# A change to a kernel

A Trainium2 kernel in raw Bass for eight cores. Each change is traced through the code before it is run; then its result is given, and at the end why.

## The inputs

From the reference program:

~~~python
kernel_name = 'mk_prb_d1_jaxref_1024_7dd415'
def setup_inputs(seed: int = 0):
    np.random.seed(seed)
    _w = jnp.asarray
    def _L0_attn_setup():
        import jax, jax.numpy as jnp
        from jax import lax
        import numpy as np
        import math
        EMBED_DIM = 1024
        NUM_HEADS = 16
        REDUCTION = 2
        key = jax.random.key(seed)
        ks = jax.random.split(key, 11)
        B, N, C = (2, 4096, EMBED_DIM)
        s = 1.0 / math.sqrt(C)
        return {'x': jax.random.normal(ks[0], (B, N, C), jnp.float32), 'q_w': jax.random.normal(ks[1], (C, C), jnp.float32) * s, 'q_b': jax.random.normal(ks[2], (C,), jnp.float32) * s, 'k_w': jax.random.normal(ks[3], (C, C), jnp.float32) * s, 'k_b': jax.random.normal(ks[4], (C,), jnp.float32) * s, 'v_w': jax.random.normal(ks[5], (C, C), jnp.float32) * s, 'v_b': jax.random.normal(ks[6], (C,), jnp.float32) * s, 'conv_w': jax.random.normal(ks[7], (C, 1, 3), jnp.float32) * 0.5, 'conv_b': jax.random.normal(ks[8], (C,), jnp.float32) * 0.1, 'out_w': jax.random.normal(ks[9], (C, C), jnp.float32) * s, 'out_b': jax.random.normal(ks[10], (C,), jnp.float32) * s}
    _L0_attn_in = _L0_attn_setup()
    def _L0_ffn_setup():
        import jax, jax.numpy as jnp
        import numpy as np
        EPS = 1e-08
        def _ternary_linear(x, w):
            alpha = jnp.mean(jnp.abs(w))
            w_t = jnp.sign(w) * (jnp.abs(w) > 0.5 * alpha).astype(w.dtype)
            w_q = w + jax.lax.stop_gradient(w_t - w)
            d = x.shape[-1]
            rms = jnp.sqrt(jnp.sum(x * x, axis=-1, keepdims=True)) / jnp.sqrt(jnp.asarray(d, x.dtype))
            x_norm = x / (rms + EPS)
            return jnp.einsum('bsd,fd->bsf', x_norm, w_q)
        key = jax.random.key(seed)
        k1, k2, k3 = jax.random.split(key, 3)
        d_model, d_ff = (1024, 4096)
        B, S = (4, 4096)
        x = jax.random.normal(k1, (B, S, d_model), dtype=jnp.float32)
        w_up = jax.random.normal(k2, (d_ff, d_model), dtype=jnp.float32) * 0.02
        w_down = jax.random.normal(k3, (d_model, d_ff), dtype=jnp.float32) * 0.02
        return {'x': x, 'w_up': w_up, 'w_down': w_down}
    _L0_ffn_in = _L0_ffn_setup()
    _d = {
        "L0_attn_x": _L0_attn_in["x"],
        "L0_attn_q_w": _L0_attn_in["q_w"],
        "L0_attn_q_b": _L0_attn_in["q_b"],
        "L0_attn_k_w": _L0_attn_in["k_w"],
        "L0_attn_k_b": _L0_attn_in["k_b"],
        "L0_attn_v_w": _L0_attn_in["v_w"],
        "L0_attn_v_b": _L0_attn_in["v_b"],
        "L0_attn_conv_w": _L0_attn_in["conv_w"],
        "L0_attn_conv_b": _L0_attn_in["conv_b"],
        "L0_attn_out_w": _L0_attn_in["out_w"],
        "L0_attn_out_b": _L0_attn_in["out_b"],
        "L0_ffn_w_up": _L0_ffn_in["w_up"],
        "L0_ffn_w_down": _L0_ffn_in["w_down"],
    }
    _x0 = _d["L0_attn_x"]
    _d["L0_attn_x"] = jax.random.normal(jax.random.fold_in(jax.random.key(seed), 1), (2, 8192, 1024), dtype=_x0.dtype)
    del _x0
    return _d
~~~

## The kernel

This version passes the check below. Parts that the changes do not touch are left out, as marked.

~~~python
import numpy as np
import ml_dtypes
from contextlib import ExitStack
import concourse.bass as bass
import concourse.mybir as mybir
from concourse.bass_utils import run_bass_kernel_spmd
F32 = mybir.dt.float32
BF16 = mybir.dt.bfloat16
FP8 = mybir.dt.float8e4
AF = mybir.ActivationFunctionType
ALU = mybir.AluOpType
AX = mybir.AxisListType
S, NQ, D, H, F = 8192, 2048, 1024, 16, 4096
CKV, QTS = 512, 512
G = D // 128
FG = F // 128
KV = S // 2
KVG = KV // 128
NCH = KV // CKV
NQT = NQ // QTS
QSUB = QTS // 128
DH = D // H
SCALE = 1.0 / float(np.sqrt(DH))
NB = 4
UR = 128 * NB
NU = S // UR
NOWN = NQ // UR
NGR = NU // 2
UW = 640
NJ = CKV // 128
WT = 1024
NPT = 4
NTERN = 64
NBLK = G * NQT
VW = 192
KVW = KV + KVG * VW
NCYC = NBLK * KVG // 2
CPB = KVG // 2
BAT = 4
NBAT = FG // BAT
def w_tile(w, width, it):
    rows, cols = w.shape
    if cols >= width:
        r, c = divmod(it, cols // width)
        return (w[r * 128:(r + 1) * 128, c * width:(c + 1) * width],
                [[width, 128], [1, width]])
    rpt = 128 * (width // cols)
    return (w[it * rpt:(it + 1) * rpt, :].rearrange("(a p) c -> p a c", p=128),
            [[width, 128], [cols, rpt // 128], [1, cols]])
def wait_all(eng, pairs):
    for s, v in pairs:
        eng.wait_ge(s, v)
POS = (3, 1, 4, 2)
SUB = (1, 3, 0, 2)
FRONT = ([("Q", 0), ("Q", 1), ("K", 0), ("V", 0), ("Q", 2), ("Q", 3)]
         + [(k, n) for n in range(1, NGR) for k in ("K", "V")])
FIRST = {kn: 8 * i for i, kn in enumerate(FRONT)}
NACC = 8 * len(FRONT)
KST = {kn: 2 * i for i, kn in enumerate([kn for kn in FRONT if kn[0] != "V"])}
NKST = 2 * len(KST)
KUSE = "".join(2 * kn[0] for kn in KST)
NFRONT, NTB = 36, 3
JOB_AT = NFRONT * [-1]
_at = 1.0
for _j in range(NFRONT, 2 * NTERN):
    if 7 <= _at % (CPB * NQT) < 13:
        _at += 13 - _at % (CPB * NQT)
    JOB_AT.append(int(_at))
    _at += 1.6 if _j < NTERN + 8 else 1.2
UP_TILE = [(t % 8) * 4 + t // 8 for t in range(32)]
WORK = [("thr", 0, 0, 1), ("thr", 0, 1, 1), ("r1", 0, 0, NB)]
for _u in range(NOWN):
    WORK += [("up", _u, fc, G) for fc in range(FG)]
    WORK += [("dn0", _u, 0, FG - 1), ("ss", _u, 0, QSUB), ("dn", _u, 0, 1)]
    for _i in range(1, 8):
        if _i == 4 and _u + 1 < NOWN:
            WORK.append(("r1", _u + 1, 0, NB))
        WORK.append(("dn", _u, _i, FG))
GROUPS = [w[:3] for w in WORK if w[0] != "dn0"]
GR = {w: r for r, w in enumerate(GROUPS)}
def lay_out(rate):
    made, end, squares = [0] * NCYC, {}, {}
    wait_sq, pos, done, credit, burst = [], 0, 0, 0.0, {}
    for c in range(NCYC):
        for _ in range(1 if c % CPB < 3 or c < JOB_AT[-1] else 2):
            if wait_sq and wait_sq[0][0] <= c:
                squares[wait_sq.pop(0)[1:]] = c
        credit = min(credit + rate, rate + 1.0)
        left = burst.get(c, 12 if c % CPB == CPB - 1 else int(credit))
        while left and pos < len(WORK):
            kind, u, i, mm = WORK[pos]
            if kind == "thr":
                ready = JOB_AT[32 * i + 31] + 1
            elif kind == "r1":
                ready = 4
            elif kind == "up" and u == 0:
                ready = JOB_AT[NTERN + 8 * (i // 8) + 7] + 1
            elif kind == "dn0" and u == 0:
                ready = JOB_AT[-1] + 1
            elif kind == "ss":
                last = (u, FG - 1)
                ready = squares[last] + 1 if last in squares else NCYC
# ... lines 103 to 109 left out
            if done == mm:
                if kind != "dn0":
                    end[kind, u, i] = c
                if kind == "up" and i % BAT == BAT - 1:
                    burst[c + 2] = 22
                    wait_sq += [(c + 3, u, f) for f in range(i - BAT + 1, i + 1)]
# ... lines 116 to 118 left out
MADE, END, SQUARES = next(x for x in (lay_out(2.0 + 0.1 * k) for k in range(100)) if x)
LAST_UP = END["up", NOWN - 1, FG - 1]
def build_nc():
    nc = bass.Bass("TRN2", target_bir_lowering=False)
    def din(name, shape):
        return nc.dram_tensor(name, shape, F32, kind="ExternalInput")
    x_rot = din("x_rot", [S, D])
    x_halo = din("x_halo", [NOWN, D])
    qwT_in = din("qwT", [D, D]); q_b = din("q_b", [128, G])
    kwT_in = din("kwT", [D, D]); k_b = din("k_b", [128, G])
    vwT_in = din("vwT", [D, D]); v_b = din("v_b", [128, G])
    owT_in = din("owT", [D, D]); out_b = din("out_b", [1, D])
    conv_w = din("conv_w", [128, 3 * G]); conv_b = din("conv_b", [128, G])
    wupT_in = din("wupT", [D, F])
    wdnT_in = din("wdnT", [F, D])
    y = nc.dram_tensor("y", [NQ, D], F32, kind="ExternalOutput")
    ident_in = nc.dram_tensor("ident", [128, 128], BF16, kind="ExternalInput")
    xo_sc = nc.dram_tensor("xo_sc", [D, NQ], BF16)
    q_sc = nc.dram_tensor("q_sc", [D, NQ], BF16)
    kt_sc = nc.dram_tensor("kt_sc", [D, KV], BF16)
    vp_sc = nc.dram_tensor("vp_sc", [D, KVG * VW], BF16)
    at_sc = nc.dram_tensor("at_sc", [D, NQ], BF16)
    yp_sc = nc.dram_tensor("yp_sc", [NQ, D], F32)
    es = ExitStack()
    def sb(name, shape, dt, scope=es):
        return scope.enter_context(nc.sbuf_tensor(name, shape, dt))
    def sem(name):
        return es.enter_context(nc.semaphore(name))
    def sems(name, n):
        return [sem(f"{name}{i}") for i in range(n)]
    qb_sb = sb("qb_sb", [128, G], F32)
    kb_sb = sb("kb_sb", [128, G], F32)
    vb_sb = sb("vb_sb", [128, G], F32)
# ... lines 152 to 165 left out
    qwT = sb("qwT_sb", [128, G * D], BF16, scope_f)
    kwT = sb("kwT_sb", [128, G * D], BF16, scope_f)
    vwT = sb("vwT_sb", [128, G * D], BF16, scope_f)
    xnT = [sb(f"xnT{i}", [128, G * 2 * UW], BF16, scope_f) for i in range(2)]
    xdT = [sb(f"xdT{i}", [128, G * CKV], BF16, scope_f) for i in range(2)]
# ... lines 171 to 186 left out
    PTW = [sb(f"ptw{i}", [128, 1024], BF16) for i in range(NPT)]
# ... lines 188 to 210 left out
    pW3 = es.enter_context(nc.psum_tensor("pw3", [128, 1024], F32))
    pG, pH = pW3[:, 0:512], pW3[:, 512:1024]
    scope_t = ExitStack()
    pT = [scope_t.enter_context(nc.psum_tensor(f"pt{i}", [128, 1024], BF16))
          for i in range(2)]
    scope_t.close()
    pW = [es.enter_context(nc.psum_tensor(f"pw{i}", [128, 1024], F32))
# ... lines 218 to 222 left out
    pO = ps[0:4]
    d_w, d_small, d_x = sems("d_w", 4), sem("d_small"), sems("d_x", 3)
    d_x0, d_halo = sems("d_x0", NB), sem("d_halo")
    v_const, d_obc = sem("v_const"), sem("d_obc")
# ... lines 227 to 247 left out
    SMALL = 6 * 16
    def n_slot(n, slot, of=2):
        return (n - slot + of - 1) // of
    def stored(k):
        return ((d_qst if KUSE[k] == "Q" else d_kst)[k % 3], 16 * KUSE[k % 3:k + 1:3].count(KUSE[k]))
    front_end = ([(a_norm, NU * NB), (p_tp, NU * NB), (v_ev, NU * NB), (g_s3, NU), (a_tap, G * NGR),
                  (v_conv, G * NGR), (p_acc, NACC), (a_acc, NACC),
                  (d_xo[0], 32), (d_xo[1], 32)]
                 + [stored(k) for k in range(NKST - 3, NKST)]
                 + [(d_vst[i], 16 * n_slot(2 * NGR, i, 3)) for i in range(3)])
    def kept(blk):
        return CPB * (blk + 1) > LAST_UP
    STORED = [blk for blk in range(NBLK) if not kept(blk)]
    ATTN_IN = 16 * len({blk // NQT for blk in STORED})
    def dn_read(k):
        u, j = divmod(k, QSUB)
        return max(END["dn", u, 2 * j + 1], END["ss", u, 0] + 2)
    def job_tile(j):
        wi, it = divmod(j % NTERN, 32)
        return wi, UP_TILE[it] if j >= NTERN and wi == 0 else it
    w_pair = (wupT_in, wdnT_in)
    def sub_rows(t, u, a):
        return t[u * UR:(u + 1) * UR, :].rearrange("(p a) c -> p a c", a=NB)[:, a, :]
    def sp_program(e):
        for a in range(NB):
            e.dma_start(out=xbuf[0][:, a * D:(a + 1) * D], in_=sub_rows(x_rot, 0, a)).then_inc(d_x0[a], 16)
        e.dma_start(out=ident_sb[:, :], in_=ident_in[:, :]).then_inc(d_small, 16)
        e.dma_start(out=xh, in_=x_halo[:, :]).then_inc(d_halo, 16)
        for vec, t in ((conv_w, cw_sb), (conv_b, cb_sb), (q_b, qb_sb), (k_b, kb_sb), (v_b, vb_sb)):
            e.dma_start(out=t[:, :], in_=vec[:, :]).then_inc(d_small, 16)
        e.dma_start(out=xbuf[1][:, :],
                    in_=x_rot[UR:2 * UR, :].rearrange("(p a) c -> p (a c)", a=NB)).then_inc(d_x[1], 16)
        def own_rows(u):
            n, ul = divmod(u, 2)
            e.wait_ge(v_ev, NB * (u + 1))
            e.dma_start(out=xo_sc[0:D, u * UR:(u + 1) * UR].rearrange("(g p) c -> p g c", p=128),
                        in_=bass.AP(xnT[n % 2], ul * UW + 128, [[G * 2 * UW, 128], [2 * UW, G], [1, UR]])
                        ).then_inc(d_xo[n % 2], 16)
        for u in range(2, NU):
            if u == 2:
                e.wait_ge(a_hn, 1)
            else:
                e.wait_ge(a_norm, NB * (u - 2))
            e.dma_start(out=xbuf[u % 3][:, :],
                        in_=x_rot[u * UR:(u + 1) * UR, :].rearrange("(p a) c -> p (a c)", a=NB)
                        ).then_inc(d_x[u % 3], 16)
            if u in (3, 4):
                own_rows(u - 3)
            elif u == 6:
                own_rows(2)
                own_rows(3)
        def front_tile(j):
            b = j % 5
            if j >= 5:
                e.wait_ge(v_abs, j - 4)
            elif b < 3:
                e.wait_ge(a_norm, NB * 14)
            else:
                e.wait_ge(a_norm, NB * 15)
            src_w, ap = w_tile(wupT_in, WT, j) if j < 32 else w_tile(wdnT_in, WT, j - 32)
            e.dma_start(out=bass.AP(xbuf[1 if b < 3 else 2], (1, 2, 3, 0, 1)[b] * WT, [[NB * D, 128]] + ap[1:]),
                        in_=src_w).then_inc(d_fl[b], 16)
        for j in range(10):
            front_tile(j)
        e.wait_ge(p_tp, NU * NB)
# ... lines 313 to 315 left out
        for n in range(NGR):
            if n == 5:
                for j in range(10, 18):
                    front_tile(j)
            elif n == 6:
                for j in range(18, 26):
                    front_tile(j)
            elif n == 7:
                for j in range(26, NFRONT):
                    front_tile(j)
            e.wait_ge(*stored(KST["K", n]))
            e.dma_start(out=ktg[0][:, n * CKV:(n + 1) * CKV],
                        in_=kt_sc[0:128, n * CKV:(n + 1) * CKV]).then_inc(d_kv0[n], 16)
            for k in (2 * n, 2 * n + 1):
                e.wait_ge(d_vst[k % 3], 16 * (k // 3 + 1))
# ... lines 331 to 333 left out
        def pair(g):
            if g == 1:
                e.wait_ge(v_abs, NFRONT)
            else:
                e.wait_ge(p_av, (g - 1) * NQT * KVG)
            for src, t in ((kt_sc, ktg), (q_sc, qg), (vp_sc, vg)):
                e.dma_start(out=t[g % 2][:, :], in_=src[g * 128:(g + 1) * 128, :]).then_inc(d_kv[g % 2], 16)
        def weight_tile(j):
            k = j - NFRONT
            if k >= NTB:
                if j < NTERN + NTB:
                    e.wait_ge(v_abs, j - NTB + 1)
                else:
                    e.wait_ge(v_tern, j - NTB - NTERN + 1)
            wi, it = job_tile(j)
            src_w, ap = w_tile(w_pair[wi], WT, it)
            e.dma_start(out=bass.AP(twb[k % NTB], 0, ap), in_=src_w).then_inc(d_tl[k % NTB], 16)
        def unit_rows(u):
            if u >= 1:
                e.wait_ge(p_f, GR["up", u - 1, FG - 1] + 1)
            e.dma_start(out=bass.AP(xf, 0, [[G * QTS, 128], [QTS, G], [1, QTS]]),
                        in_=xo_sc[0:D, u * QTS:(u + 1) * QTS].rearrange("(g p) c -> p g c", p=128)
                        ).then_inc(d_xf, 16)
        def rows_of_x(k):
            u, j = divmod(k, QSUB)
            if k < 2:
                e.wait_ge(v_tern, NTERN)
            else:
                e.wait_ge(d_yp[k % 2], 16 * (k // 2))
            e.dma_start(out=xo[k % 2][:, :], in_=sub_rows(x_rot, u, SUB[j])).then_inc(d_xo2[k % 2], 16)
        unit_rows(0)
        e.dma_start(out=obc[:, :], in_=bass.AP(out_b, 0, [[0, 128], [1, D]])).then_inc(d_obc, 16)
        for c in range(NCYC):
            for j in range(NFRONT, 2 * NTERN):
                if JOB_AT[j] - 5 == c or (c == 0 and JOB_AT[j] < 5):
                    weight_tile(j)
            if c % (CPB * NQT) == 2 and c // (CPB * NQT) + 1 < G:
                pair(c // (CPB * NQT) + 1)
            for u in range(1, NOWN):
# ... lines 373 to 377 left out
            for k in range(2, NOWN * QSUB):
                if c == dn_read(k - 2) + 3:
                    rows_of_x(k)
            if c == LAST_UP + 2:
                e.wait_ge(p_f, GR["up", NOWN - 1, FG - 1] + 1)
                for i in range(2):
                    e.wait_ge(d_at[i], 16 * n_slot(len(STORED), i))
                for g in range(G):
                    w = QTS * sum(blk // NQT == g for blk in STORED)
                    if w:
                        e.dma_start(out=attnT[:, g * NQ:g * NQ + w],
                                    in_=at_sc[g * 128:(g + 1) * 128, 0:w]).then_inc(d_attn, 16)
        e.wait_ge(p_f, len(GROUPS))
        for k in range(NOWN * QSUB):
            e.wait_ge(d_yp[k % 2], 16 * (k // 2 + 1))
            if k >= 8:
                e.wait_ge(d_y[k % 8], 16)
            e.dma_start(out=yo[k % 8][:, :], in_=yp_sc[k * 128:(k + 1) * 128, :]).then_inc(d_yo[k % 8], 16)
        for i in range(8):
            e.wait_ge(d_y[i], 32)
    def pool_program(e):
        e.wait_ge(d_x0[NB - 1], 16)
        for h in range(2):
            e.dma_start(out=bass.AP(qwT, h * 512, [[G * D, 128], [D, G], [1, 512]]),
                        in_=qwT_in[:, h * 512:(h + 1) * 512].rearrange("(g p) c -> p g c", p=128)
                        ).then_inc(d_w[h], 16)
        e.wait_ge(d_x[1], 16)
        for i, (src, t) in enumerate(((kwT_in, kwT), (vwT_in, vwT))):
            e.dma_start(out=bass.AP(t, 0, [[G * D, 128], [D, G], [1, D]]),
                        in_=src[:, :].rearrange("(g p) c -> p g c", p=128)).then_inc(d_w[2 + i], 16)
        def shifted(u):
            n, ul = divmod(u, 2)
            e.wait_ge(v_ev, NB * (u + 1))
            e.tensor_copy(bass.AP(xnT[n % 2], ul * UW + 1, [[G * 2 * UW, 128], [2 * UW, G], [1, 127]]),
                          bass.AP(xnT[n % 2], ul * UW + 256, [[G * 2 * UW, 128], [2 * UW, G], [1, 127]]))
            if u % 4 == 0:
                e.wait_ge(v_halo, 1)
                last = bass.AP(halo_t, u // 4, [[G * NOWN, 128], [NOWN, G], [1, 1]])
            else:
                pn, pul = divmod(u - 1, 2)
                last = bass.AP(xnT[pn % 2], pul * UW + 256 + 127, [[G * 2 * UW, 128], [2 * UW, G], [1, 1]])
            e.tensor_copy(bass.AP(xnT[n % 2], ul * UW, [[G * 2 * UW, 128], [2 * UW, G], [1, 1]]),
                          last).then_inc(g_s3, 1)
        def store_fm(kn, dst, col, halves=range(2)):
            for h in halves:
                k = KST[kn] + h
                e.wait_ge(a_acc, FIRST[kn] + 4 * h + 4)
                e.dma_start(out=dst[h * 512:(h + 1) * 512, col:col + 512].rearrange("(g p) c -> p g c", p=128),
                            in_=kst[k % 3][:, :]).then_inc(d_kst[k % 3], 16)
        def store_rows(n):
            for h in range(2):
                k = 2 * n + h
                e.wait_ge(a_acc, FIRST["V", n] + 4 * h + 4)
                e.dma_start(out=bass.AP(vp_sc, (n * NJ + 2 * h) * VW,
                                        [[KVG * VW, 128], [128 * KVG * VW, G], [1, 2 * VW]]),
                            in_=vst[k % 3][:, :]).then_inc(d_vst[k % 3], 16)
        for u in range(4):
            shifted(u)
        store_fm(("K", 0), kt_sc, 0)
        shifted(4)
        shifted(5)
        store_rows(0)
        for n in range(1, NGR):
            for h in range(2):
                if 2 * n + 4 < NU:
                    shifted(2 * n + 4 + h)
                store_fm(("K", n), kt_sc, n * CKV, [h])
            store_rows(n)
        def plus_bias(k):
            e.wait_ge(d_xo2[k % 2], 16 * (k // 2 + 1))
            if k == 0:
                e.wait_ge(d_obc, 16)
            e.tensor_tensor(xo[k % 2][:, :], xo[k % 2][:, :], obc[:, :], ALU.add).then_inc(g_xo, 1)
        for c in range(NCYC + CPB):
            blk = c // CPB - 1
            if c % CPB == 4 and blk in STORED:
                g, qt = divmod(blk, NQT)
                e.wait_ge(v_att, blk + 1)
                e.dma_start(out=at_sc[g * 128:(g + 1) * 128, qt * QTS:(qt + 1) * QTS],
                            in_=atb[blk % 2][:, :]).then_inc(d_at[blk % 2], 16)
            if c == CPB * NQT * (G - 1) + 4:
                e.wait_ge(p_av, (G - 1) * NQT * KVG)
                e.dma_start(out=bass.AP(kvw, 0, [[2 * KVW, 128], [D, G], [1, D]]),
                            in_=owT_in[:, :].rearrange("(g p) c -> p g c", p=128)).then_inc(d_ow, 16)
            if c == JOB_AT[-1] + 3:
                plus_bias(0)
                plus_bias(1)
            for k in range(NOWN * QSUB):
                u, j = divmod(k, QSUB)
                if c == dn_read(k) + 2:
                    e.wait_ge(v_f, GR["dn", u, 2 * j + 1] + 1)
                    e.dma_start(out=yp_sc[k * 128:(k + 1) * 128, :], in_=xo[k % 2][:, :]).then_inc(d_yp[k % 2], 16)
                if k >= 2 and c == dn_read(k - 2) + 4:
                    plus_bias(k)
    def act_program(s):
        s.wait_ge(v_const, 1)
        def rstd(u):
            b = u % 3
            s.wait_ge(v_aggr, NB * (u + 1))
            s.activation(lnt[b][:, 0:NB], mv[b][:, 1:2 * NB:2], AF.Ln,
                         bias=epsln[:, 0:1], scale=1.0).then_inc(a_ln, 1)
            s.wait_ge(a_ln, u + 1)
            s.activation(lnt[b][:, NB:2 * NB], lnt[b][:, 0:NB], AF.Exp,
                         bias=0.0, scale=-0.5).then_inc(a_rs, 1)
            if u < NOWN:
                if u >= 1:
                    s.wait_ge(v_r1, 3 * u)
                s.activation(rmt[:, 0:NB], mv[b][:, 1:2 * NB:2], AF.Ln,
                             bias=tiny[:, 0:1], scale=1.0).then_inc(a_rms, 1)
                s.wait_ge(a_rms, 2 * u + 1)
                s.activation(rmt[:, NB:2 * NB], rmt[:, 0:NB], AF.Exp, bias=0.0, scale=0.5).then_inc(a_rms, 1)
        def norm_rows(u, a):
            if a == 0:
                s.wait_ge(v_nmr, u + 1)
                if u == 1:
                    s.wait_ge(p_ht, 1)
                if u >= 2:
                    s.wait_ge(p_tp, NB * (u - 1))
            s.activation(nbuf[u % 2][:, a * D:(a + 1) * D], xbuf[u % 3][:, a * D:(a + 1) * D],
                         AF.Identity, bias=lnt[u % 3][:, 2 * NB + a:2 * NB + a + 1],
                         scale=lnt[u % 3][:, NB + a:NB + a + 1]).then_inc(a_norm, 1)
        def left_tap(n, g):
            i = n * G + g
            if g == 0:
                s.wait_ge(g_s3, 2 * n + 2)
            if i >= 3:
                s.wait_ge(v_conv, i - 2)
            s.activation(cacc[i % 3][:, :],
                         bass.AP(xnT[n % 2], g * 2 * UW, [[G * 2 * UW, 128], [UW, 2], [1, 256]]),
                         AF.Identity, bias=cb_sb[:, g:g + 1], scale=cw_sb[:, g * 3:g * 3 + 1]).then_inc(a_tap, 1)
        def out_fm(kn, og, bias):
            r, k = FIRST[kn] + og, KST[kn] + og // 4
            s.wait_ge(p_acc, r + 1)
            if og % 4 == 0 and k >= 3:
                s.wait_ge(*stored(k - 3))
            s.activation(kst[k % 3][:, (og % 4) * 512:(og % 4) * 512 + 512], acc[r % 6][:, 0:512],
                         AF.Identity, bias=bias[:, og:og + 1], scale=1.0).then_inc(a_acc, 1)
        def store_queries(u, h):
            k = KST["Q", u] + h
            s.wait_ge(a_acc, FIRST["Q", u] + 4 * h + 4)
            s.dma_start(out=q_sc[h * 512:(h + 1) * 512, u * UR:(u + 1) * UR].rearrange("(g p) c -> p g c", p=128),
                        in_=kst[k % 3][:, :]).then_inc(d_qst[k % 3], 16)
        def out_rows(n, i):
            r, k = FIRST["V", n] + i, 2 * n + i // 4
            s.wait_ge(p_acc, r + 1)
            if i % 4 == 0 and k >= 3:
                s.wait_ge(d_vst[k % 3], 16 * (k // 3))
            jg, half = divmod(i, 2)
            s.activation(bass.AP(vst[k % 3], half * 8 * VW + (jg % 2) * VW,
                                 [[G * 2 * VW, 128], [2 * VW, 4], [128, 2], [1, 64]]),
                         acc[r % 6][:, 0:512].rearrange("p (g h c) -> p g h c", g=4, h=2),
                         AF.Identity, bias=0.0, scale=1.0).then_inc(a_acc, 1)
        rstd(0)
        for a in range(NB):
            norm_rows(0, a)
        s.wait_ge(v_hag, 1)
        s.activation(lnt[2][0:NOWN, 0:1], mv[2][0:NOWN, 1:2], AF.Ln,
                     bias=epsln[0:NOWN, 0:1], scale=1.0).then_inc(a_hln, 1)
        s.wait_ge(a_hln, 1)
        s.activation(lnt[2][0:NOWN, 1:2], lnt[2][0:NOWN, 0:1], AF.Exp, bias=0.0, scale=-0.5).then_inc(a_hrs, 1)
        s.wait_ge(v_hnm, 1)
        s.activation(nbuf[1][0:NOWN, 0:D], xh, AF.Identity,
                     bias=lnt[2][0:NOWN, 2:3], scale=lnt[2][0:NOWN, 1:2]).then_inc(a_hn, 1)
        rstd(1)
        for a in range(NB):
            norm_rows(1, a)
        s.wait_ge(d_small, SMALL)
        rstd(2)
        for i in range(G):
            out_fm(("Q", 0), i, qb_sb)
            if i < 4:
                norm_rows(2, i)
            else:
                left_tap(0, i - 4)
            if i % 4 == 3:
                store_queries(0, i // 4)
        rstd(3)
        for i in range(G):
            out_fm(("Q", 1), i, qb_sb)
            if i < 4:
                left_tap(0, 4 + i)
            else:
                norm_rows(3, i - 4)
            if i % 4 == 3:
                store_queries(1, i // 4)
        rstd(4)
        for i in range(G):
            out_fm(("K", 0), i, kb_sb)
            left_tap(1, i)
            if i % 2 == 0:
                norm_rows(4, i // 2)
        rstd(5)
        for i in range(G):
            out_rows(0, i)
            if i < 4:
                norm_rows(5, i)
        rstd(6)
        for u in (2, 3):
            for i in range(G):
                out_fm(("Q", u), i, qb_sb)
                if i < 4:
                    norm_rows(4 + u, i)
                if i % 4 == 3:
                    store_queries(u, i // 4)
            rstd(5 + u)
        for n in range(1, NGR):
            for i in range(G):
                out_fm(("K", n), i, kb_sb)
                if n + 1 < NGR:
                    left_tap(n + 1, i)
                if i >= 4 and 2 * n + 6 < NU:
                    norm_rows(2 * n + 6, i - 4)
            if 2 * n + 7 < NU:
                rstd(2 * n + 7)
            for i in range(G):
                out_rows(n, i)
                if i < 4 and 2 * n + 7 < NU:
                    norm_rows(2 * n + 7, i)
            if 2 * n + 8 < NU:
                rstd(2 * n + 8)
        def exps(n):
            s.wait_ge(p_qk, n + 1)
            if n >= NPT:
                s.wait_ge(p_av, n - NPT + 1)
            s.activation(PTW[n % NPT][:, :], pW[n % 2][:, :], AF.Exp, bias=0.0, scale=SCALE).then_inc(a_e, 1)
        def gelus(u, b):
            k = u * NBAT + b
            s.wait_ge(v_f, GR["up", u, b * BAT + BAT - 1] + 1)
            s.activation(hT[:, b * BAT * QTS:(b + 1) * BAT * QTS], stage[k % 2][:, :], AF.Gelu).then_inc(a_g, 1)
        def rms_of_hidden(u):
            s.wait_ge(v_f, GR["ss", u, 0] + 1)
            s.activation(r2t[:, QSUB:2 * QSUB], r2t[:, 0:QSUB], AF.Ln, bias=0.0, scale=1.0 / F).then_inc(a_l2, 1)
            s.wait_ge(a_l2, u + 1)
            s.activation(r2t[:, 2 * QSUB:3 * QSUB], r2t[:, QSUB:2 * QSUB], AF.Exp,
                         bias=0.0, scale=0.5).then_inc(a_e2, 1)
# ... lines 613 to 628 left out
    def dve_program(v):
        for t in vst:
            v.memset(bass.AP(t, 64, [[G * 2 * VW, 128], [VW, 2 * G], [1, 64]]), 1.0)
        v.memset(ones_bsq[:, :], 1.0)
        v.memset(ones_sq[:, :], 1.0)
        v.memset(tiny[:, :], 1e-30)
        v.memset(epsln[:, :], 1e-5).then_inc(v_const, 1)
        def stats(u, a):
            b = u % 3
            if a == 0:
                if u == 0:
                    v.wait_ge(v_const, 1)
                else:
                    v.wait_ge(d_x[b], 16 * (u // 3 + (1 if b else 0)))
                if u >= 3:
                    v.wait_ge(a_norm, NB * (u - 2))
                if u == 1:
                    v.wait_ge(v_hag, 1)
                if u == 2:
                    v.wait_ge(a_hn, 1)
            if u == 0:
                v.wait_ge(d_x0[a], 16)
            if NB * u + a >= 1:
                v.wait_ge(v_aggr, NB * u + a)
            v.bn_stats(stat[:, 0:6], xbuf[b][:, a * D:a * D + 512])
            v.bn_stats(stat[:, 6:12], xbuf[b][:, a * D + 512:a * D + 1024]).then_inc(v_stat, 1)
            v.wait_ge(v_stat, NB * u + a + 1)
            v.bn_aggr(mv[b][:, a * 2:a * 2 + 2], stat[:, :]).then_inc(v_aggr, 1)
        def shift(u):
            b = u % 3
            v.wait_ge(v_aggr, NB * (u + 1))
            v.wait_ge(a_rs, u + 1)
            v.scalar_tensor_tensor(lnt[b][:, 2 * NB:3 * NB], mv[b][:, 0:2 * NB:2], -1.0,
                                   lnt[b][:, NB:2 * NB], ALU.mult, ALU.mult).then_inc(v_nmr, 1)
            if u < NOWN:
                v.wait_ge(a_rms, 2 * u + 2)
                v.tensor_mul(rmt[:, 2 * NB:3 * NB], rmt[:, NB:2 * NB], lnt[b][:, NB:2 * NB]).then_inc(v_r1, 1)
                v.wait_ge(v_r1, 3 * u + 1)
                v.tensor_scalar(rmt[:, 3 * NB:4 * NB], rmt[:, 2 * NB:3 * NB], 1e-8, None,
                                ALU.add).then_inc(v_r1, 1)
                v.wait_ge(v_r1, 3 * u + 2)
                c = u * NB
                v.reciprocal(r1c[:, c:c + 2], rmt[:, 3 * NB + 1:4 * NB:2])
                v.reciprocal(r1c[:, c + 2:c + 4], rmt[:, 3 * NB:4 * NB:2]).then_inc(v_r1, 1)
        def evacuate(u, rows=range(NB)):
            n, ul = divmod(u, 2)
            for a in rows:
                v.wait_ge(p_tp, NB * u + a + 1)
                if a == 0 and ul == 0 and n >= 2:
                    v.wait_ge(v_conv, G * (n - 1))
                    v.wait_ge(g_s3, 2 * n - 1)
                    if n < 4:
                        v.wait_ge(p_acc, FIRST["Q", 2 * n - 3] + 8)
                        v.wait_ge(d_xo[n % 2], 32)
                v.tensor_copy(bass.AP(xnT[n % 2], ul * UW + POS[a] * 128, [[G * 2 * UW, 128], [2 * UW, G], [1, 128]]),
                              pT[(NB * u + a) % 2][:, 0:G * 128]).then_inc(v_ev, 1)
        def conv(n, g):
            i = n * G + g
            c = cacc[i % 3]
            def cols(off):
                return bass.AP(xnT[n % 2], g * 2 * UW + off, [[G * 2 * UW, 128], [UW, 2], [1, 256]])
            v.wait_ge(a_tap, i + 1)
            if i == 0:
                v.wait_ge(d_small, SMALL)
            v.scalar_tensor_tensor(c[:, :], cols(384), cw_sb[:, g * 3 + 1:g * 3 + 2], c[:, :],
                                   ALU.mult, ALU.add).then_inc(v_mid, 1)
            v.wait_ge(v_mid, i + 1)
            if g == 0 and n >= 2:
                v.wait_ge(p_acc, FIRST["V", n - 2] + 8)
            v.scalar_tensor_tensor(xdT[n % 2][:, g * CKV:(g + 1) * CKV], cols(128),
                                   cw_sb[:, g * 3 + 2:g * 3 + 3], c[:, :],
                                   ALU.mult, ALU.add).then_inc(v_conv, 1)
# ... lines 701 to 711 left out
                wi = j // 32
                v.wait_ge(v_abs, j + 1)
                v.reduce_sum(asum[:, NTERN + wi:NTERN + wi + 1], asum[:, 32 * wi:32 * (wi + 1)],
                             axis=AX.X).then_inc(v_asum, 1)
        for a in range(NB):
            stats(0, a)
        shift(0)
        v.wait_ge(d_halo, 16)
        v.wait_ge(v_aggr, NB)
        v.bn_stats(stat[0:NOWN, 0:6], xh[:, 0:512])
        v.bn_stats(stat[0:NOWN, 6:12], xh[:, 512:1024]).then_inc(v_hst, 1)
        v.wait_ge(v_hst, 1)
        v.bn_aggr(mv[2][0:NOWN, 0:2], stat[0:NOWN, :]).then_inc(v_hag, 1)
        v.wait_ge(a_hrs, 1)
        v.scalar_tensor_tensor(lnt[2][0:NOWN, 2:3], mv[2][0:NOWN, 0:1], -1.0, lnt[2][0:NOWN, 1:2],
                               ALU.mult, ALU.mult).then_inc(v_hnm, 1)
        evacuate(0)
        v.wait_ge(p_ht, 1)
        v.tensor_copy(halo_t[:, :], pT[0][:, 0:G * NOWN]).then_inc(v_halo, 1)
        for a in range(NB):
            stats(1, a)
        shift(1)
        evacuate(1)
        for a in range(NB):
            stats(2, a)
        shift(2)
        for g in range(G):
            conv(0, g)
            if g < 4:
                stats(3, g)
            if g == 4:
                shift(3)
        for a in range(NB):
            stats(4, a)
        shift(4)
        evacuate(2)
        evacuate(3)
        for g in range(G):
            conv(1, g)
            if g < 4:
                stats(5, g)
            if g == 4:
                shift(5)
        evacuate(4)
        for a in range(NB):
            stats(6, a)
        evacuate(5)
        shift(6)
        for u in (7, 8, 9):
            for a in range(NB):
                stats(u, a)
            if u < 9:
                shift(u)
        for n in range(1, NGR - 1):
            for g in range(G):
                if 2 * n + 4 < NU:
                    evacuate(2 * n + 4 + g // NB, [g % NB])
                conv(n + 1, g)
            if 2 * n + 7 < NU:
                shift(2 * n + 7)
            for u in (2 * n + 8, 2 * n + 9):
                if u < NU:
                    for a in range(NB):
                        stats(u, a)
            if 2 * n + 8 < NU:
                shift(2 * n + 8)
            if n >= 4:
                for j in range(*((0, 4), (4, 9), (9, NFRONT))[n - 4]):
                    abs_sum(j)
        wait_all(v, front_end)
        def ternary(j):
            k, jj = j - NFRONT, j - NTERN
            tile = twb[k % NTB]
            wi, it = job_tile(j)
            if wi == 0:
                c = (it // 4) * F + (it % 4) * WT
                dst = wup8[:, c:c + WT]
            else:
                dst = wdn8[:, it * WT:(it + 1) * WT]
            v.wait_ge(d_tl[k % NTB], 16 * (k // NTB + 1))
            if jj == 0:
                v.wait_ge(v_thr, 2)
# ... lines 794 to 799 left out
        def norm_copies(blk):
            v.wait_ge(p_av, (blk + 1) * KVG)
            if blk >= 1:
                v.wait_ge(v_num, blk)
                v.wait_ge(v_att, blk)
            v.tensor_copy(denb[0:64, :], pAV[0][64:128, 0:QTS])
            v.tensor_copy(rawb[0:64, :], pAV[0][0:64, 0:QTS]).then_inc(v_lo, 1)
            v.tensor_copy(denb[64:128, :], pAV[1][0:64, 0:QTS])
            v.tensor_copy(rawb[64:128, :], pAV[1][64:128, 0:QTS]).then_inc(v_hi, 1)
        def norm_half(blk, h):
            v.wait_ge(v_lo, blk + 1)
            v.wait_ge(v_hi, blk + 1)
            v.reciprocal(denb[:, h * 256:h * 256 + 256], denb[:, h * 256:h * 256 + 256]).then_inc(v_rcp, 1)
# ... lines 813 to 826 left out
        def diagonals(u):
            if u >= 1:
                v.wait_ge(p_f, GR["r1", u - 1, 0] + 1)
            for j in range(NB):
                ins = v.tensor_scalar(dg[:, j * 128:(j + 1) * 128], ident_sb[:, :],
                                      r1c[:, u * NB + j:u * NB + j + 1], None, ALU.mult)
            ins.then_inc(v_dg, 1)
        def scale_rows(u, gs):
            v.wait_ge(d_xf, 16 * (u + 1))
            v.wait_ge(v_f, GR["r1", u, 0] + 1)
            for g in gs:
                v.tensor_mul(xf[:, g * QTS:(g + 1) * QTS], xf[:, g * QTS:(g + 1) * QTS],
                             bcf[:, :]).then_inc(v_xf, 1)
# ... lines 840 to 853 left out
        def read_group(kind, u, i):
# ... lines 855 to 857 left out
            if kind == "thr":
                v.tensor_scalar(thr_t[i][:, :], bank[:, 0:1], 0.5 / (F * D), None, ALU.mult).then_inc(v_f, 1)
                v.wait_ge(v_f, r + 1)
                v.tensor_scalar(nthr_t[i][:, :], thr_t[i][:, :], -1.0, None, ALU.mult).then_inc(v_thr, 1)
            elif kind == "r1":
                if u >= 1:
                    v.wait_ge(v_xf, G * u)
                v.tensor_copy(bcf[:, :], bank[:, 0:QTS]).then_inc(v_f, 1)
            elif kind == "up":
                k = u * NBAT + i // BAT
                if k >= 2:
                    v.wait_ge(a_g, k - 1)
                v.tensor_copy(stage[k % 2][:, (i % BAT) * QTS:(i % BAT + 1) * QTS],
                              bank[:, 0:QTS]).then_inc(v_f, 1)
            elif kind == "ss":
                if u >= 1:
                    v.wait_ge(a_l2, u)
# ... lines 875 to 890 left out
        for c in range(NCYC):
            blk = c // CPB - 1
            if c % CPB < 2 and blk >= 0:
                norm_half(blk, c % CPB)
            elif c % CPB == 2 and blk >= 0:
                norm_out(blk)
            for j in range(2 * NTERN):
# ... lines 898 to 925 left out
    def pe_program(t):
        def halo_rows():
            t.wait_ge(a_hn, 1)
            t.wait_ge(v_ev, NB - 1)
            for g in range(G):
                ins = t.transpose(pT[0][:, g * NOWN:(g + 1) * NOWN], nbuf[1][0:NOWN, g * 128:(g + 1) * 128],
                                  ident_sb[0:NOWN, 0:NOWN])
            ins.then_inc(p_ht, 1)
        t.wait_ge(d_small, SMALL)
        def turn(u, rows=range(NB)):
            for a in rows:
                k = NB * u + a
                t.wait_ge(a_norm, k + 1)
                if k == NB:
                    t.wait_ge(v_halo, 1)
                if k >= 2:
                    t.wait_ge(v_ev, k - 1)
                for g in range(G):
                    ins = t.transpose(pT[k % 2][:, g * 128:(g + 1) * 128],
                                      nbuf[u % 2][:, a * D + g * 128:a * D + (g + 1) * 128], ident_sb[:, :])
                ins.then_inc(p_tp, 1)
        def free_acc(r):
            if r >= 6:
                t.wait_ge(a_acc, r - 5)
        def queries(u, cols=range(G)):
            n, ul = divmod(u, 2)
            t.wait_ge(v_ev, NB * (u + 1))
            for og in cols:
                if u == 0 and og % 4 == 0:
                    t.wait_ge(d_w[og // 4], 16)
                r = FIRST["Q", u] + og
                free_acc(r)
                for ic in range(G):
                    c = ic * 2 * UW + ul * UW + 128
                    ins = t.matmul(acc[r % 6][:, 0:512], qwT[:, ic * D + og * 128:ic * D + og * 128 + 128],
                                   xnT[n % 2][:, c:c + 512], start=(ic == 0), stop=(ic == G - 1))
                ins.then_inc(p_acc, 1)
        def keys(n):
            t.wait_ge(d_w[2], 16)
            for og in range(G):
                r = FIRST["K", n] + og
                free_acc(r)
                for ic in range(G):
                    if og == 0:
                        t.wait_ge(v_conv, n * G + ic + 1)
                    ins = t.matmul(acc[r % 6][:, 0:512], kwT[:, ic * D + og * 128:ic * D + og * 128 + 128],
                                   xdT[n % 2][:, ic * CKV:(ic + 1) * CKV], start=(ic == 0), stop=(ic == G - 1))
                ins.then_inc(p_acc, 1)
                if n >= 1 and 2 * n + 4 < NU:
                    turn(2 * n + 4 + og // NB, [og % NB])
        def value_rows(n):
            t.wait_ge(d_w[3], 16)
            for i in range(G):
                jg, half = divmod(i, 2)
                r = FIRST["V", n] + i
                free_acc(r)
                for ic in range(G):
                    c = ic * CKV + jg * 128
                    ins = t.matmul(acc[r % 6][:, 0:512], xdT[n % 2][:, c:c + 128],
                                   vwT[:, ic * D + half * 512:ic * D + half * 512 + 512],
                                   start=(ic == 0), stop=(ic == G - 1))
                ins.then_inc(p_acc, 1)
                if n == 0:
                    turn(4 + i // NB, [i % NB])
        for n in range(NGR):
            if n == 0:
                turn(0)
                halo_rows()
                queries(0, range(4))
                turn(1)
                queries(0, range(4, G))
                queries(1)
                turn(2)
                turn(3)
            if n == 1:
                queries(2)
                queries(3)
            keys(n)
            value_rows(n)
        def scores(n):
            blk, kc = divmod(n, KVG)
            g, qt = divmod(blk, NQT)
            col = qt * QTS
            k_tile, q_tile = ktg[g % 2], qg[g % 2]
            if kc == 0 and qt == 0:
                if g >= 1:
                    t.wait_ge(d_kv[g % 2], 48 * ((g + 1) // 2))
                else:
                    t.wait_ge(d_q0, 16)
            if blk == 0 and kc % NJ == 0:
                t.wait_ge(d_kv0[kc // NJ], 32)
            if n >= 2:
                t.wait_ge(a_e, n - 1)
            elif n == 0:
                t.wait_ge(v_ev, NU * NB)
            else:
                t.wait_ge(a_acc, NACC)
            t.matmul(pW[n % 2][:, 0:QTS], k_tile[0:64, kc * 128:(kc + 1) * 128],
                     q_tile[0:64, col:col + QTS], start=True, stop=True)
            t.matmul(pW[n % 2][:, 512:512 + QTS], k_tile[64:128, kc * 128:(kc + 1) * 128],
                     q_tile[64:128, col:col + QTS], start=True, stop=True).then_inc(p_qk, 1)
        def values(n, heads=range(2)):
            blk, kc = divmod(n, KVG)
            t.wait_ge(a_e, n + 1)
            c = kc * VW
            for hd in heads:
                if kc == 0 and blk >= 1:
                    t.wait_ge((v_lo, v_hi)[hd], blk)
                ins = t.matmul(pAV[hd][:, 0:QTS], vg[(blk // NQT) % 2][:, c + hd * 64:c + hd * 64 + 128],
                               PTW[n % NPT][:, hd * 512:hd * 512 + QTS], start=(kc == 0), stop=(kc == KVG - 1))
            if hd == 1:
                ins.then_inc(p_av, 1)
        def feed_forward():
            def bank(kind, u, i):
                r = GR[kind, u, i]
                if r >= 2:
                    t.wait_ge(v_f, r - 1)
                return pF[r % 2]
# ... lines 1044 to 1048 left out
            def spread_r1(u):
                t.wait_ge(v_dg, u + 1)
                b = bank("r1", u, 0)
                for j in range(NB):
                    ins = t.matmul(b[:, j * 128:(j + 1) * 128], ones_bsq[:, :], dg[:, j * 128:(j + 1) * 128],
                                   start=True, stop=True)
                    if j == NB - 1:
                        ins.then_inc(p_f, 1)
                    yield
            yield from spread_r1(0)
            for u in range(NOWN):
# ... lines 1060 to 1073 left out
                for i in range(8):
                    j, half = divmod(i, 2)
                    if i == 4 and u + 1 < NOWN:
                        yield from spread_r1(u + 1)
                    b = bank("dn", u, i)
                    for fc in range(FG):
                        if i == 0 and fc % BAT == 0:
                            t.wait_ge(a_g, u * NBAT + fc // BAT + 1)
                        if i == 0 and fc == FG - 1:
                            t.wait_ge(v_acc, FG * (u + 1))
                            bs = bank("ss", u, 0)
# ... lines 1085 to 1147 left out
def kernel(**inputs):
    x = np.ascontiguousarray(np.asarray(inputs["L0_attn_x"], dtype=np.float32))
    B = x.shape[0]
# ... lines 1151 to 1155 left out
    common = dict(
        qwT=flip("L0_attn_q_w"), q_b=by_row("L0_attn_q_b"),
        kwT=flip("L0_attn_k_w"), k_b=by_row("L0_attn_k_b"),
        vwT=flip("L0_attn_v_w"), v_b=by_row("L0_attn_v_b"),
        owT=flip("L0_attn_out_w"), out_b=f32c(inputs["L0_attn_out_b"]).reshape(1, D),
        conv_w=np.ascontiguousarray(
# ... lines 1162 to 1187 left out
~~~

## The check

Each version is built for the chip and then run in the instruction-level simulator with its race detector on. The run must end, and the outputs must be finite and agree with the reference within bounds. A version can fail by a data race, a semaphore race, a deadlock, NaN or inf, wrong values, a read of memory that it has not written, or a refusal by the build. The simulator fills memory that was never written with NaN and refuses most reads of bytes that still belong to an earlier tile. The race detector takes semaphore waits and drains, with what follows from them, as order. Queue order serves between TensorE's matmuls and transposes, except in the row-tile case below; on another engine it does not order a compute instruction's write after an earlier compute instruction's read, whatever the distance. It also counts as data races, when nothing orders them, two engines on one PSUM bank and 32-partition quadrant, reads included; two matmuls from different row tiles of one tiling mode into one bank and quadrant; and two Pool instructions in which different Q7 cores both read or both write the same 16 partitions, the cores being counted from each operand's start partition. A wait on an engine's compute instruction covers its earlier compute instructions. Most reads of SBUF or PSUM bytes last written under another tensor's name are refused, padding included.

## Change 1, to the kernel above

~~~diff
--- before.py
+++ after.py
@@ -52,7 +52,7 @@
         eng.wait_ge(s, v)
 POS = (3, 1, 4, 2)
 SUB = (1, 3, 0, 2)
-FRONT = ([("Q", 0), ("Q", 1), ("K", 0), ("V", 0), ("Q", 2), ("Q", 3)]
+FRONT = ([("Q", 0), ("Q", 1), ("K", 0), ("Q", 2), ("Q", 3), ("V", 0)]
          + [(k, n) for n in range(1, NGR) for k in ("K", "V")])
 FIRST = {kn: 8 * i for i, kn in enumerate(FRONT)}
 NACC = 8 * len(FRONT)
@@ -275,6 +275,7 @@
         e.dma_start(out=xh, in_=x_halo[:, :]).then_inc(d_halo, 16)
         for vec, t in ((conv_w, cw_sb), (conv_b, cb_sb), (q_b, qb_sb), (k_b, kb_sb), (v_b, vb_sb)):
             e.dma_start(out=t[:, :], in_=vec[:, :]).then_inc(d_small, 16)
+        e.wait_ge(d_w[0], 16)
         e.dma_start(out=xbuf[1][:, :],
                     in_=x_rot[UR:2 * UR, :].rearrange("(p a) c -> p (a c)", a=NB)).then_inc(d_x[1], 16)
         def own_rows(u):
@@ -286,6 +287,7 @@
         for u in range(2, NU):
             if u == 2:
                 e.wait_ge(a_hn, 1)
+                e.wait_ge(d_w[2], 16)
             else:
                 e.wait_ge(a_norm, NB * (u - 2))
             e.dma_start(out=xbuf[u % 3][:, :],
@@ -398,13 +400,13 @@
     def pool_program(e):
         e.wait_ge(d_x0[NB - 1], 16)
         for h in range(2):
+            if h == 1:
+                e.wait_ge(d_x[1], 16)
             e.dma_start(out=bass.AP(qwT, h * 512, [[G * D, 128], [D, G], [1, 512]]),
                         in_=qwT_in[:, h * 512:(h + 1) * 512].rearrange("(g p) c -> p g c", p=128)
                         ).then_inc(d_w[h], 16)
-        e.wait_ge(d_x[1], 16)
-        for i, (src, t) in enumerate(((kwT_in, kwT), (vwT_in, vwT))):
-            e.dma_start(out=bass.AP(t, 0, [[G * D, 128], [D, G], [1, D]]),
-                        in_=src[:, :].rearrange("(g p) c -> p g c", p=128)).then_inc(d_w[2 + i], 16)
+        e.dma_start(out=bass.AP(kwT, 0, [[G * D, 128], [D, G], [1, D]]),
+                    in_=kwT_in[:, :].rearrange("(g p) c -> p g c", p=128)).then_inc(d_w[2], 16)
         def shifted(u):
             n, ul = divmod(u, 2)
             e.wait_ge(v_ev, NB * (u + 1))
@@ -431,9 +433,15 @@
                 e.dma_start(out=bass.AP(vp_sc, (n * NJ + 2 * h) * VW,
                                         [[KVG * VW, 128], [128 * KVG * VW, G], [1, 2 * VW]]),
                             in_=vst[k % 3][:, :]).then_inc(d_vst[k % 3], 16)
-        for u in range(4):
-            shifted(u)
-        store_fm(("K", 0), kt_sc, 0)
+        shifted(0)
+        shifted(1)
+        e.wait_ge(d_x[0], 16)
+        e.dma_start(out=bass.AP(vwT, 0, [[G * D, 128], [D, G], [1, D]]),
+                    in_=vwT_in[:, :].rearrange("(g p) c -> p g c", p=128)).then_inc(d_w[3], 16)
+        store_fm(("K", 0), kt_sc, 0, [0])
+        shifted(2)
+        store_fm(("K", 0), kt_sc, 0, [1])
+        shifted(3)
         shifted(4)
         shifted(5)
         store_rows(0)
@@ -538,53 +546,64 @@
         s.wait_ge(v_hnm, 1)
         s.activation(nbuf[1][0:NOWN, 0:D], xh, AF.Identity,
                      bias=lnt[2][0:NOWN, 2:3], scale=lnt[2][0:NOWN, 1:2]).then_inc(a_hn, 1)
+        s.wait_ge(d_small, SMALL)
+        for i in range(4):
+            out_fm(("Q", 0), i, qb_sb)
+        store_queries(0, 0)
         rstd(1)
         for a in range(NB):
             norm_rows(1, a)
-        s.wait_ge(d_small, SMALL)
-        rstd(2)
+        for i in range(4, G):
+            out_fm(("Q", 0), i, qb_sb)
+        store_queries(0, 1)
         for i in range(G):
-            out_fm(("Q", 0), i, qb_sb)
             if i < 4:
-                norm_rows(2, i)
-            else:
-                left_tap(0, i - 4)
-            if i % 4 == 3:
-                store_queries(0, i // 4)
-        rstd(3)
-        for i in range(G):
+                left_tap(0, 2 * i)
+                left_tap(0, 2 * i + 1)
             out_fm(("Q", 1), i, qb_sb)
-            if i < 4:
-                left_tap(0, 4 + i)
-            else:
-                norm_rows(3, i - 4)
             if i % 4 == 3:
                 store_queries(1, i // 4)
-        rstd(4)
         for i in range(G):
             out_fm(("K", 0), i, kb_sb)
+            if i == 1:
+                rstd(2)
+            if 2 <= i < 6:
+                norm_rows(2, i - 2)
+        rstd(3)
+        for a in range(NB):
+            norm_rows(3, a)
+        for i in range(G):
+            out_fm(("Q", 2), i, qb_sb)
             left_tap(1, i)
-            if i % 2 == 0:
-                norm_rows(4, i // 2)
+            if i % 4 == 3:
+                store_queries(2, i // 4)
+        for i in range(G):
+            out_fm(("Q", 3), i, qb_sb)
+            if i == 2:
+                rstd(4)
+            if 3 <= i < 7:
+                norm_rows(4, i - 3)
+            if i % 4 == 3:
+                store_queries(3, i // 4)
         rstd(5)
         for i in range(G):
             out_rows(0, i)
             if i < 4:
                 norm_rows(5, i)
-        rstd(6)
-        for u in (2, 3):
-            for i in range(G):
-                out_fm(("Q", u), i, qb_sb)
-                if i < 4:
-                    norm_rows(4 + u, i)
-                if i % 4 == 3:
-                    store_queries(u, i // 4)
-            rstd(5 + u)
+            elif i == 4:
+                rstd(6)
+            if i >= 4:
+                norm_rows(6, i - 4)
+        rstd(7)
         for n in range(1, NGR):
             for i in range(G):
                 out_fm(("K", n), i, kb_sb)
                 if n + 1 < NGR:
                     left_tap(n + 1, i)
+                if n == 1 and i < 4:
+                    norm_rows(7, i)
+                if n == 1 and i == 4:
+                    rstd(8)
                 if i >= 4 and 2 * n + 6 < NU:
                     norm_rows(2 * n + 6, i - 4)
             if 2 * n + 7 < NU:
@@ -732,41 +751,40 @@
             stats(1, a)
         shift(1)
         evacuate(1)
-        for a in range(NB):
-            stats(2, a)
-        shift(2)
         for g in range(G):
             conv(0, g)
-            if g < 4:
-                stats(3, g)
-            if g == 4:
-                shift(3)
-        for a in range(NB):
-            stats(4, a)
-        shift(4)
+        for u in (2, 3):
+            for a in range(NB):
+                stats(u, a)
+            shift(u)
         evacuate(2)
         evacuate(3)
         for g in range(G):
             conv(1, g)
-            if g < 4:
-                stats(5, g)
-            if g == 4:
-                shift(5)
+            if g >= 4:
+                stats(4, g - 4)
+        shift(4)
+        for a in range(NB):
+            stats(5, a)
+        shift(5)
         evacuate(4)
         for a in range(NB):
             stats(6, a)
+        shift(6)
         evacuate(5)
-        shift(6)
-        for u in (7, 8, 9):
-            for a in range(NB):
-                stats(u, a)
-            if u < 9:
-                shift(u)
+        for a in range(NB):
+            stats(7, a)
+        shift(7)
         for n in range(1, NGR - 1):
             for g in range(G):
                 if 2 * n + 4 < NU:
                     evacuate(2 * n + 4 + g // NB, [g % NB])
                 conv(n + 1, g)
+                if n == 1 and g in (3, 7):
+                    for a in range(NB):
+                        stats(8 + g // 4, a)
+                if n == 1 and g == 3:
+                    shift(8)
             if 2 * n + 7 < NU:
                 shift(2 * n + 7)
             for u in (2 * n + 8, 2 * n + 9):
@@ -995,12 +1013,12 @@
                 turn(1)
                 queries(0, range(4, G))
                 queries(1)
+            keys(n)
+            if n == 0:
                 turn(2)
                 turn(3)
-            if n == 1:
                 queries(2)
                 queries(3)
-            keys(n)
             value_rows(n)
         def scores(n):
             blk, kc = divmod(n, KVG)
~~~

### Trace

1. Hunks in order.
 - `FRONT`: V0 moves behind Q2 and Q3. `FIRST` becomes Q0 0, Q1 8, K0 16, Q2 24, Q3 32, V0 40, K1 48. `KST`, `KUSE` skip V and stay the same.
 - SP: `d_w[0]` wait before the `xbuf[1]` load; `d_w[2]` wait before the u=2 load.
 - Pool: second qwT half behind `d_x[1]`; kwT follows; vwT moves behind `shifted(1)` and `d_x[0]` >= 16; K0 stores interleave with `shifted(2)`, `shifted(3)`.
 - ACT: Q0 split round unit 1; taps, `rstd`, `norm_rows` for units 2 to 8 move.
 - DVE: `stats`/`shift` of units 2 to 9 move among the convs.
 - PE: `keys(0)`, turns 2 and 3, Q2, Q3, then `value_rows(0)`.

2. Accumulator numbering. PE emits Q0, Q1, K0, Q2, Q3, V0, K1, and ACT drains in that same order, so `p_acc` and `a_acc` counts equal `FIRST + og + 1`. Banks: r=6 waits `a_acc` >= 1, r=24 >= 19, r=48 >= 43. Each wait names the drain of r-6, so the rotation over six banks holds.

3. Start-up cycle? SP waits `d_w[0]`; Pool issues that after `d_x0[3]`, which SP queued earlier. Pool's h=1 then waits `d_x[1]`, released by SP. SP at u=2 waits `d_w[2]`; kwT needs nothing beyond `d_x[1]`. The chain goes one way. `d_small` was queued before the new SP wait, and 6 transfers give 96.

4. Pool's `d_x[0]` >= 16: could unit 6's load meet it early? Unit 6 is issued after `a_norm` >= 16, hence after norm of unit 3, whose `stats(3,0)` waited `d_x[0]` >= 16 through `v_aggr`. Unit 3's increments have all arrived by then, so only they can meet 16. Likewise unit 4 on `d_x[1]` needs `a_norm` >= 8, which follows unit 1's landing.

5. ACT's first part. Out of Q0 0..3 needs `v_ev` 4 and `d_w[0]`. `evacuate(0)` on DVE precedes `stats(1)`, so PE can run. r=0..3 needs no free bank. `rstd(1)` waits `v_aggr` 8 and `v_r1` 3; `norm_rows(1)` waits `p_ht` 1, and PE's `halo_rows` precedes Q0. PE `turn(1)` follows; then Q0 4..7 needs `d_w[1]`. All producers stand ahead of the consumers.

6. Q1 and the first taps. `left_tap(0,0)` waits `g_s3` 2, from `shifted(0)`, `shifted(1)`, with `v_ev` 8 and `v_halo`. DVE is already at `conv(0,*)`. Tap 3 waits `v_conv` 1, tap 7 waits `v_conv` 5; the convs need taps 0 to 4. `keys(0)` waits `v_conv` ic+1. No cycle. `own_rows` at SP u=3, u=4 needs `v_ev` 4 and 8 only.

7. K0. `rstd(2)` follows `out_fm(K0,1)`, needing p_acc 18. `keys(0)` needs conv 0, completed on DVE before `stats(2)`, and no unit-2 data. `stats(2)` waits `d_x[2]` 16 and `a_hn`, so the halo's use of `mv[2]` and `lnt[2]` has ended; `rstd(2)` gets this through `v_aggr` 12. `shift(2)` waits `a_rs` 3 and `a_rms` 6, both given before `norm_rows(2)` asks for `v_nmr` 3. `nbuf[0]` is free at `p_tp` 4. `rstd(3)` after the loop needs `v_aggr` 16, `v_r1` 9: `shift(2)` then `stats(3)` give them.

8. Turns 2 and 3, queries 2. `turn(2)` k=8 waits `a_norm` 9, `v_ev` 7. `turn(3)` k=12 waits `v_ev` 11, from `evacuate(2)`, which stands behind `shift(3)`; that needs `a_rs` 4 and `a_rms` 8 from `rstd(3)`, given after K0. Q2 asks `v_ev` 12, Q3 16.

9. Staging slots. Q2's k=6 waits `stored(3)` = `d_qst[0]` 32; k=7 waits `stored(4)` = `d_kst[1]` 16; k=8 (Q3) waits `stored(5)` = `d_kst[2]` 16. Pool sends k=4 at `a_acc` 20 after `shifted(1)`, then `shifted(2)` at `v_ev` 12, then k=5 at `a_acc` 24. ACT has passed 24 before Q2, and `v_ev` 12 needs only ACT's units 2 and 3. `left_tap(1,0)` asks `g_s3` 4, so `shifted(3)` at `v_ev` 16, which DVE reaches before `conv(1)`. Closed.

10. Units 4 and 5. `stats(4)` sits in conv(1,4..7), whose taps are all in ACT's Q2 loop; `rstd(4)` is in Q3 at i=2, later. `norm_rows(4)` waits `v_nmr` 5 and `p_tp` 12. `rstd(5)` precedes `out_rows(0)`; `stats(5)` needs `a_norm` 12. In `value_rows(0)`, `turn(4)` k=18 waits `v_ev` 17: `evacuate(4)` follows `shift(5)`, released by `rstd(5)`. Its overwrite of `xnT[0]` waits `v_conv` 8, `g_s3` 3 (`shifted(2)` reads unit 1's edge), `p_acc` 16 and `d_xo[0]` 32: every reader is covered.

11. Unit 6 inside V0. `out_rows(0,4)` needs p_acc 45, hence `turn(4)`; available. `rstd(6)` waits `v_aggr` 28: `stats(6)` is behind `evacuate(4)` but ahead of `evacuate(5)`. `norm_rows(6,0)` waits `v_nmr` 7 and `p_tp` 20. `turn(5,[2])` k=22 waits `v_ev` 21, from `evacuate(5)` behind `shift(6)`, whose `a_rs` 7 was already signalled. No loop closes.

12. vwT: `d_w[3]` guards `value_rows(0)`. Pool issues it before `store_fm(K0)`, and needs `d_x[0]` from unit 3, which rests on `a_norm` 4. Nothing before that needs V0.

13. K1 loop, units 7 and 8. `rstd(7)` waits `v_aggr` 32; `stats(7)` follows `evacuate(5)`. `norm_rows(7)` waits `p_tp` 24. At i=4 ACT has issued taps (2,0..4), tap 20 needing `v_conv` 18; `rstd(8)` needs `v_aggr` 36, and DVE does `stats(8)` after conv(2,3), which needs tap (2,3). `shift(8)` follows on `a_rs` 9. `norm_rows(8)` waits `p_tp` 28, finished before `out_fm(K1,4)`. `evacuate(6)` waits `p_acc` 40 (Q3 done), `g_s3` 5, `d_xo[1]` 32. `conv(2,0)` waits `p_acc` 48, the last V0 read of `xdT[0]`. `stats(9)` at g=7 needs `a_norm` 28; `shift(9)` then meets `rstd(9)` after the K1 loop, as do units 10 onward.

14. Counters and reuse. `stats`, `rstd`, `shift`, `norm_rows` each still run 0, 1, 2, ... in order, so `v_aggr`, `a_rs`, `v_nmr`, `a_norm` keep their meaning. Rewriting `lnt[u%3]`, `mv[u%3]` is ordered by `stats` waiting `a_norm` 4(u-2), carried to ACT by `v_aggr`.

15. Partly unseen: three SP lines after `p_tp` 64 wait on and load from the front end; `KST` is unchanged, and nothing is judged from them. The attention part uses `NACC`, unchanged.

16. Weighing: no fault was found. The riskiest new access is `evacuate(4)` overwriting `xnT[0]` after the reorder, closed by `v.wait_ge(g_s3, 2 * n - 1)` with the `p_acc` and `d_xo` waits. A pass is expected, the remaining risk being a circular wait among the re-threaded units.

Verdict before the run: it passes the check (chance of passing: 88 in 100).

### Result

The version passed the check. It also gave the right result on a Trainium2 chip.

## Why change 1 passed

A near version deadlocked:

~~~text
DeadlockException: Deadlock detected!
simulate(): machine quiescent with 5 timeline(s) still parked — deadlock:
  Core 0: PE waits for DVE, DVE waits for ACT, ACT waits for PE.
  Core 0: PE is stuck at I-8634 (EventSemaphore, just before kernel.py:960): v_ev (Sem132) is 24 and must be >= 25. DVE I-1202 (TensorCopy, kernel.py:702) would add 1, but comes 29 instructions after I-1173, where DVE is stuck; 39 more instructions would add to it.
[cut]
~~~

From that version to this one:

~~~diff
--- before.py
+++ after.py
@@ -773,10 +773,7 @@
         shift(6)
         evacuate(5)
-        for u in (7, 8):
-            for a in range(NB):
-                stats(u, a)
-            shift(u)
         for a in range(NB):
-            stats(9, a)
+            stats(7, a)
+        shift(7)
         for n in range(1, NGR - 1):
             for g in range(G):
@@ -784,4 +781,9 @@
                     evacuate(2 * n + 4 + g // NB, [g % NB])
                 conv(n + 1, g)
+                if n == 1 and g in (3, 7):
+                    for a in range(NB):
+                        stats(8 + g // 4, a)
+                if n == 1 and g == 3:
+                    shift(8)
             if 2 * n + 7 < NU:
                 shift(2 * n + 7)
~~~

The most fragile place is unit 8's statistics. `shift(8)` waits `a_rs` 9, which `rstd(8)` gives inside ACT's K1 loop after `out_fm` of K1 item 4, so at `p_acc` 53. PE reaches that only past its interleaved transposes: `turn(6,[2])`, k=26, waits `v_ev` 25, which is `evacuate(6,[0])`.

The near version ran `shift(8)` and `stats(9)` before the loop holding that evacuation. The message fits: PE lacks `v_ev` 25, and its evacuation lies 29 DVE instructions past the stuck one. From the `a_rs` wait in `shift(8)` there are 1 for its arithmetic, 22 for `stats(9)`, 5 waits of `evacuate(6)` and the copy: 29. ACT is likely at K1 item 3, waiting `p_acc` 52 while PE has given 51; the message does not print that wait.

Here `if n == 1 and g == 3:` holds `shift(8)` until all four rows of unit 6 are evacuated. PE can then finish K1 item 4, whose turn needs only `v_ev` 27. `evacuate(7,[0])` is first needed by item 6. The deciding rule is from the code: each engine runs its waits in queue order.

The trace in hindsight. The forecast was right. Step 13 decided it. It placed `stats(8)` after conv(2,3) and let `shift(8)` follow `a_rs` 9, but it left out one link that rules out `shift(8)` before the loop: PE's k=26 waits `v_ev` 25 between K1 items 2 and 3. Step 16 named a data risk, `evacuate(4)`, instead of this wait cycle, though it kept a circular wait as the remaining doubt; the run settles that doubt for this build. Step 15 set aside the left-out SP lines and judged nothing from them.

To carry over. When statistics or normalisation of later units move across loops on several engines, check that no engine waits for a value produced deep in another engine's loop before issuing the evacuations needed by the transposes that come ahead of that value.
